# A change to a kernel

A Trainium2 kernel in raw Bass. Each change is traced through the code before it is run; then its result is given, and at the end why.

## The inputs

The reference program's inputs, by name, type and shape:

~~~text
L0_attn_a_x: float32 [16, 256, 128]
L0_attn_a_w_qkv: float32 [384, 128]
L0_attn_a_b_qkv: float32 [384]
L0_attn_a_w_out: float32 [128, 128]
L0_attn_a_b_out: float32 [128]
L0_attn_a_omega: float32 [2, 16, 8, 32]
L0_attn_a_quad_nodes: float32 [2]
L0_attn_a_quad_weights: float32 [2]
L0_attn_b_ln_g: float32 [128]
L0_attn_b_ln_b: float32 [128]
L0_attn_b_in_proj_w: float32 [512, 128]
L0_attn_b_conv_w: float32 [256, 1, 4]
L0_attn_b_conv_b: float32 [256]
L0_attn_b_x_proj_w: float32 [40, 256]
L0_attn_b_dt_proj_w: float32 [256, 8]
L0_attn_b_dt_proj_b: float32 [256]
L0_attn_b_A_log: float32 [256, 16]
L0_attn_b_D: float32 [256]
L0_attn_b_out_proj_w: float32 [128, 256]
L0_attn_b_glu_w: float32 [256, 128]
L0_attn_b_glu_b: float32 [256]
L0_ffn_w_gate: float32 [352, 128]
L0_ffn_w_up: float32 [352, 128]
L0_ffn_w_down: float32 [128, 352]
~~~

## The kernel

This version passes the check below. Parts that the changes do not touch are left out, as marked.

~~~python
from contextlib import ExitStack
from copy import copy
import concourse.bass as bass
from concourse import mybir
ALU = mybir.AluOpType
ACT = mybir.ActivationFunctionType
AXIS = mybir.AxisListType
F32 = mybir.dt.float32
BF16 = mybir.dt.bfloat16
U32 = mybir.dt.uint32
P = 128
C = 128
BATCH, SEQ = 16, 256
SEQS = 2
TILES = SEQS * SEQ // P
TOK = SEQS * SEQ
GROUPS = BATCH // SEQS
HEADS, HD = 16, 8
NODES, FEAT = 2, 32
PAIRS = HEADS // 2
PH = NODES * FEAT
HALF = HEADS // 2
CE = HD + 1
CR = HALF * CE
CHUNKS = SEQ // P
HID = 352
FP4_BLOCK = 16
HCH = [(0, 128), (128, 128), (256, 96)]
INNER, STATES, TAPS, RANK = 256, 16, 4, 8
DT = INNER // P
SLOTS = SEQS * PAIRS
PARTS = 3
BC = 2 * STATES
LN_EPS = 1e-5
EXP_LOW, EXP_HIGH = 2.0611536224385579e-09, 4.8516519540979028e+08
EXPONENT = 0x7F800000
ROUND = 1.5 * 2.0 ** 22
STATE_BUFFERS = 3
S_BUFFERS = 3
QKV_BANKS = [2, 3, 1, 0]
assert SLOTS == STATES
class Group:
    def __init__(self, register, offset):
        self.register, self.offset = register, offset
    def times(self, factor, plus):
        constant = self.offset * factor + plus
        return constant if self.register is None else self.register * factor + constant
class Turn:
    def __init__(self, register, i):
        offset = 0 if register is not None else i
        self.new, self.mid, self.old = [Group(register, offset - k) for k in range(3)]
        self.is_first = i == 0
        self.is_draining = i == GROUPS
        self.is_last = i == GROUPS + 1
        self.has_new = i < GROUPS
        self.has_mid = 1 <= i <= GROUPS
        self.has_old = i >= 2
class Events:
    def __init__(self, sem, per_group, unit):
        self.sem, self.per_group, self.unit = sem, per_group, unit
    def at(self, group, n):
        return group.times(self.per_group * self.unit, (2 * self.per_group + n) * self.unit)
def build(nc, x_in, w_qkv_t, b_qkv, w_out_t, b_out, omega_t, nodes, weights, ln_g, ln_b, in_wx_t,
# ... lines 64 to 66 left out
    def sb(name, shape, dtype=F32):
        return ctx.enter_context(nc.sbuf_tensor(name, shape, dtype))
    def sem(name):
        return ctx.enter_context(nc.semaphore(name))
    every_event = []
    def events(name, per_group, unit=1):
        e = Events(sem(name), per_group, unit)
        every_event.append(e)
        return e
    with ctx:
        bank = ctx.enter_context(nc.psum_tensor("bank", [P, 8, 512], F32))
# ... lines 78 to 170 left out
        scaled = sem("weights_scaled")
        class Norm:
            def __init__(self, name):
                self.stats = sb(name + "_stats", [P, TILES, 6])
                self.mean_var = sb(name + "_mv", [P, TILES, 2])
                self.rstd = sb(name + "_rstd", [P, TILES])
                self.counted = events(name + "_counted", 1)
                self.var = events(name + "_var", 1)
                self.eps = events(name + "_eps", 1)
                self.dev = events(name + "_rstd_ready", 1)
                self.normed = events(name + "_normed", TILES)
        class Quant:
            def __init__(self, name, n, rounded, magic):
                self.n, self.blocks = n, n // FP4_BLOCK
                self.scale = sb(name + "_scale", [P, self.blocks])
                self.inv = sb(name + "_inv", [P, self.blocks])
                self.rounded = rounded[:, 0:n]
                self.magic = magic[:, 0:n]
        class Ffn:
            def __init__(self, name, first_bank, result):
                self.bank = first_bank
                self.out = result
                self.reused = True
                self.norm = Norm(name + "_ln")
                self.xq = sb(name + "_xq", [P, TILES * C])
                self.xqt = sb(name + "_xqt", [P, TOK])
                rounded = sb(name + "_rounded", [P, 2 * HID])
                magic = sb(name + "_magic", [P, 2 * HID])
                self.quant_x = Quant(name + "_qx", TILES * C, rounded, magic)
                self.tanh = self.h = self.hq = sb(name + "_h", [P, 2, HID])
                self.ht = sb(name + "_ht", [P, 2, 3, P])
                self.quant_h = Quant(name + "_qh", 2 * HID, rounded, magic)
                self.steps = events(name + "_vector_steps", 7 + 2 * 7)
                self.x_rounded = events(name + "_x_rounded", 1)
                self.xq_done = events(name + "_xq", 1)
                self.xt_ps = events(name + "_xt_in_psum", 1)
                self.xt = events(name + "_xt", 1)
                self.gates_ps = events(name + "_gates_in_psum", 2)
                self.gu_ps = events(name + "_gate_up_in_psum", 2)
                self.tanh_done = events(name + "_tanh", 2)
                self.gu_used = events(name + "_gate_up_used", 2)
                self.h_lifted = events(name + "_h_plus_magic", 2)
                self.h_rounded = events(name + "_h_rounded", 2)
                self.hq_done = events(name + "_hq", 2)
                self.ht_ps = events(name + "_ht_in_psum", 2)
                self.ht_done = events(name + "_ht", 2)
                self.down_ps = events(name + "_down_in_psum", 2)
                self.result = events(name + "_result", 2)
        norm_a = Norm("a_ln")
        norm_o = Norm("b_outer_ln")
        norm_i = Norm("b_inner_ln")
        ffn_a = Ffn("a_ffn", 0, bank[:, 2:4, HID:HID + C])
        ffn_b = Ffn("b_ffn", 4, bank[:, 6, 0:2 * C].rearrange("p (t c) -> p t c", c=C))
        ffn_b_aside = copy(ffn_b)
        ffn_b_aside.bank, ffn_b_aside.out = ffn_a.bank, ffn_a.out
        ffn_b_last = copy(ffn_b_aside)
        ffn_b_last.tanh = ffn_b_last.h = ffn_b_last.hq = ffn_a.h
        ffn_b_last.ht, ffn_b_last.quant_h, ffn_b_last.reused = ffn_a.ht, ffn_a.quant_h, False
        late = Group(None, GROUPS - 2)
        x_loaded = events("x_loaded", 1, 16)
        stored = events("stored", 1, 16)
        residual = events("a_residual_plus_bias", 1)
        xnt_ps = events("a_xnt_in_psum", 1)
        xnt = events("a_xnt", 1)
        qkv_ps = events("a_qkv_in_psum", TILES)
        qk_done = events("a_qk_biased", TILES)
        v_done = events("a_v_biased", TILES)
        squared = events("a_squared", 1)
        sumsq = events("a_sum_of_squares", 1)
        sumsq_max = events("a_sum_guarded", 1)
        norm_log = events("a_log_of_sum", 1)
        rnorm_rough = events("a_rnorm_before_newton", 1)
        newton = events("a_newton_steps", 3)
        rnorm_done = events("a_rnorm", 1)
        zn_done = events("a_zn", SEQS)
        znt_ps = events("a_znt_in_psum", SEQS)
        znt_done = events("a_znt", SEQS)
        proj_ps = events("a_proj_in_psum", SLOTS)
        exp_done = events("a_exp", SLOTS)
        sq_done = events("a_proj_squared", SLOTS)
        clipped = events("a_exp_clipped", SLOTS)
        feat_done = events("a_features", SLOTS)
        s_ps = events("a_scores_in_psum", SLOTS)
        s_diag_done = events("a_scores_masked", SLOTS)
        s_cross_done = events("a_scores_cross", SLOTS)
        ctx_ps = events("a_context_in_psum", SLOTS)
        ctx_t_done = events("a_context_t", SEQS)
        ctx_tok_ps = events("a_context_by_token_in_psum", SEQS)
        den_steps = events("a_denominator_steps", 2 * SEQS)
        att_done = events("a_attention", SEQS)
        att_t_ps = events("a_attention_t_in_psum", 1)
        att_t_done = events("a_attention_t", 1)
        proj_out_ps = events("a_out_proj_in_psum", 1)
        x1_done = events("a_x1", 1)
        xskip_done = events("b_x_plus_skip", 1)
        xnt_b_ps = events("b_xnt_in_psum", 1)
        xnt_b_done = events("b_xnt", 1)
        xp_ps = events("b_x_in_psum", DT)
        tapped_done = events("b_x_times_taps", DT)
        conv_steps = events("b_conv_sums", DT * (TAPS - 1))
        half_x_done = events("b_half_x", DT)
        tanh_x_done = events("b_tanh_x", DT)
        u_done = events("b_u", DT)
        z_ps = events("b_z_in_psum", DT)
# ... lines 275 to 309 left out
        def tiles_of(dram, group):
            start = group.times(TILES, 0)
            rows = dram[start:start + TILES] if group.register is None else dram[bass.ds(start, TILES)]
            return rows.rearrange("j p c -> p j c")
        def turns(engine, body):
            body(Turn(None, 0))
            body(Turn(None, 1))
            with engine.Fori(2, GROUPS) as i:
                body(Turn(i, 2))
            body(Turn(None, GROUPS))
            body(Turn(None, GROUPS + 1))
        carried = sem("waits_carried")
        def carry_wait(engine):
            engine.sem_inc(carried, 1)
        block = ctx.enter_context(nc.Block())
        @block.sync
        def _(sp):
# ... lines 327 to 333 left out
            for e in every_event:
                if e is not x_loaded:
                    sp.sem_inc(e.sem, 2 * e.per_group * e.unit)
            sp.dma_start(wnat[:, 0:2 * P].rearrange("p (k c) -> p k c", k=2),
# ... lines 338 to 345 left out
            def load_x(group):
                sp.wait_ge(norm_a.normed.sem, norm_a.normed.at(group, 0))
                carry_wait(sp)
                sp.wait_ge(residual.sem, residual.at(group, 0))
                carry_wait(sp)
                sp.dma_start(xa[:], tiles_of(x_tiles, group)).then_inc(x_loaded.sem, 16)
            def load(dst, src):
                sp.dma_start(dst, src).then_inc(loaded, 16)
# ... lines 354 to 369 left out
            def store_out(group):
                sp.wait_ge(ffn_b.result.sem, ffn_b.result.at(group, 2))
                carry_wait(sp)
                sp.dma_start(tiles_of(out_tiles, group), x4[:]).then_inc(stored.sem, 16)
# ... lines 374 to 382 left out
        def _(pool):
# ... lines 384 to 429 left out
            def scale_hidden(f, group, pair):
                q = f.quant_h
                pool.wait_ge(f.h_lifted.sem, f.h_lifted.at(group, pair + 1))
                pool.tensor_tensor(q.rounded, q.rounded, q.magic, ALU.subtract).then_inc(
                    f.h_rounded.sem, 1)
                pool.wait_ge(f.h_rounded.sem, f.h_rounded.at(group, pair + 1))
                pool.wait_ge(f.ht_ps.sem, f.ht_ps.at(group, pair))
                pool.tensor_tensor(
                    blocks(f.hq[:].rearrange("p t n -> p (t n)")),
                    blocks(q.rounded), across(q.scale[:], q.blocks), ALU.mult).then_inc(
                        f.hq_done.sem, 1)
            def read_out(group, s):
                pool.wait_ge(state_done.sem, state_done.at(group, s + 1))
# ... lines 443 to 448 left out
            def attention_rest(turn, k):
                new, mid = turn.new, turn.mid
                if turn.has_new and k == 0:
                    deviation(norm_a, new)
                if turn.has_mid and k == 2:
                    deviation(ffn_a.norm, mid)
                if turn.has_new and k == 3:
                    if turn.is_first:
                        pool.wait_ge(loaded, 16 * LOADS)
                    pool.wait_ge(x_loaded.sem, x_loaded.at(new, 1))
                    pool.wait_ge(x1_done.sem, x1_done.at(mid, 1))
                    pool.tensor_tensor(
                        xab[:], xa[:], bout[:].unsqueeze(1).broadcast_to([P, TILES, C]), ALU.add
                    ).then_inc(residual.sem, 1)
                if turn.has_mid and k in (8, 12):
                    scale_hidden(ffn_a, mid, (k - 8) // 4)
                if turn.is_last and k in (2, 6):
                    scale_hidden(ffn_b_aside, late, (k - 2) // 4)
                if turn.has_new and k == 9:
                    pool.wait_ge(rnorm_rough.sem, rnorm_rough.at(new, 1))
                    pool.tensor_tensor(newton_t[:], rnorm[:], rnorm[:], ALU.mult).then_inc(
                        newton.sem, 1)
                    pool.wait_ge(newton.sem, newton.at(new, 1))
                    pool.tensor_tensor(newton_t[:], newton_t[:], sumsq_qk[:], ALU.mult).then_inc(
                        newton.sem, 1)
                    pool.wait_ge(newton.sem, newton.at(new, 2))
                    carry_wait(pool)
                    pool.tensor_scalar(newton_t[:], newton_t[:], -0.5, 1.5, ALU.mult, ALU.add
                                       ).then_inc(newton.sem, 1)
                    pool.wait_ge(newton.sem, newton.at(new, 3))
                    pool.tensor_tensor(rnorm[:], rnorm[:], newton_t[:], ALU.mult).then_inc(
                        rnorm_done.sem, 1)
                if turn.has_mid and k == 15:
                    deviation(norm_o, mid)
# ... lines 483 to 547 left out
            def body(turn):
# ... lines 549 to 554 left out
                if turn.is_last:
                    scale_hidden(ffn_b, turn.old, 0)
                    scale_hidden(ffn_b_last, turn.old, 1)
            turns(pool, body)
        @block.scalar
        def _(act):
            def features_in(ga, s):
                act.wait_ge(proj_ps.sem, proj_ps.at(ga, s + 1))
                act.wait_ge(feat_done.sem, feat_done.at(ga, s - 1))
                act.activation(expf[:, s % 2], bank[:, 0], ACT.Exp,
                                           bias=minus_s[:], scale=root2s[:]).then_inc(
                                               exp_done.sem, 1)
                act.activation(sqf[:, s % 2], bank[:, 0], ACT.Square).then_inc(sq_done.sem, 1)
# ... lines 568 to 577 left out
            def c_out(gb, s):
                act.wait_ge(bc_ps.sem, bc_ps.at(gb, s + 1))
                act.wait_ge(read_done.sem, read_done.at(gb, max(s + 1 - STATE_BUFFERS, 0)))
                act.activation(c_row[:, s % STATE_BUFFERS], bank[:, 5], ACT.Copy).then_inc(c_row_done.sem, 1)
            def cross(ga, s):
                act.wait_ge(s_diag_done.sem, s_diag_done.at(ga, s + 1))
                act.wait_ge(ctx_ps.sem, ctx_ps.at(ga, max(s + 1 - S_BUFFERS, 0)))
                act.activation(s_sb[:, s % S_BUFFERS, :, P:SEQ], bank[:, 1:3, P:SEQ], ACT.Copy).then_inc(
                    s_cross_done.sem, 1)
            def context_t(group, b):
                act.wait_ge(ctx_ps.sem, ctx_ps.at(group, PAIRS * (b + 1)))
                act.wait_ge(ctx_tok_ps.sem, ctx_tok_ps.at(group, b))
                act.activation(ctx_t[:], bank[0:CR, 3], ACT.Copy).then_inc(ctx_t_done.sem, 1)
            def ffn_tanh(f, group, pair):
                act.wait_ge(f.gates_ps.sem, f.gates_ps.at(group, pair + 1))
                if f.reused:
                    act.wait_ge(f.gu_used.sem, f.gu_used.at(group, pair))
                act.activation(f.tanh[:], bank[:, f.bank:f.bank + 2, 0:HID], ACT.Tanh, scale=0.5
                               ).then_inc(f.tanh_done.sem, 1)
            def ffn_ht(f, group, pair):
                act.wait_ge(f.ht_ps.sem, f.ht_ps.at(group, pair + 1))
                act.activation(
                    f.ht[:, :, 0:2], bank[:, f.bank:f.bank + 2, 0:2 * P].rearrange(
                        "p b (k t) -> p b k t", t=P), ACT.Copy)
                act.activation(f.ht[0:96, :, 2], bank[0:96, f.bank:f.bank + 2, 2 * P:3 * P],
                               ACT.Copy).then_inc(f.ht_done.sem, 1)
            def attention_rest(turn, k):
                new, mid = turn.new, turn.mid
                if turn.has_mid and k == 0:
                    act.wait_ge(att_t_ps.sem, att_t_ps.at(mid, 1))
                    act.activation(att_t[:], bank[:, 0], ACT.Copy).then_inc(att_t_done.sem, 1)
                if turn.has_new and k == 2:
                    act.wait_ge(xnt_ps.sem, xnt_ps.at(new, 1))
                    act.activation(xnt_a[:], bank[:, 0], ACT.Copy).then_inc(xnt.sem, 1)
                if turn.has_new and k == 4:
                    for t in range(TILES):
                        act.wait_ge(qkv_ps.sem, qkv_ps.at(new, t + 1))
                        act.activation(qk[:, t], bank[:, QKV_BANKS[t], 0:2 * C], ACT.Copy
                                       ).then_inc(qk_done.sem, 1)
                        act.activation(
                            vext[:, t].rearrange("p g (h e) -> p g h e", e=CR + CE)[:, :, :, 0:HD],
                            bank[:, QKV_BANKS[t], 2 * C:3 * C].rearrange(
                                "p (g h d) -> p g h d", g=2, d=HD), ACT.Copy).then_inc(
                                    v_done.sem, 1)
                if turn.has_new and k == 5:
                    act.wait_ge(qk_done.sem, qk_done.at(new, TILES))
                    act.activation(qk_sq[:].rearrange("p k t -> p (k t)"),
                                   qk[:].rearrange("p t c -> p (t c)"), ACT.Square).then_inc(squared.sem, 1)
                if turn.has_mid and k == 5:
                    act.wait_ge(ffn_a.xt_ps.sem, ffn_a.xt_ps.at(mid, 1))
                    act.activation(ffn_a.xqt[:], bank[:, 0], ACT.Copy).then_inc(ffn_a.xt.sem, 1)
                if turn.has_mid and k in (6, 11):
                    ffn_tanh(ffn_a, mid, (k - 6) // 5)
                if turn.is_last and k in (0, 5):
                    ffn_tanh(ffn_b_aside, late, k // 5)
                if turn.is_last and k in (3, 7):
                    ffn_ht(ffn_b_aside, late, (k - 3) // 4)
                if turn.has_new and k == 7:
                    act.wait_ge(sumsq_max.sem, sumsq_max.at(new, 1))
                    act.activation(rnorm[:], sumsq_qk[:], ACT.Ln).then_inc(norm_log.sem, 1)
                    act.wait_ge(norm_log.sem, norm_log.at(new, 1))
                    act.activation(rnorm[:], rnorm[:], ACT.Exp, scale=-0.5).then_inc(
                        rnorm_rough.sem, 1)
                if turn.has_new and k == 12:
                    for b in range(SEQS):
                        act.wait_ge(znt_ps.sem, znt_ps.at(new, b + 1))
                        act.activation(
                            znt[:, b], bank[:, 3].rearrange("p (k t) -> p k t", k=2), ACT.Copy
                        ).then_inc(znt_done.sem, 1)
                if turn.has_mid and k in (9, 13):
                    ffn_ht(ffn_a, mid, (k - 9) // 4)
            def mixer_rest(turn, k):
                mid, old = turn.mid, turn.old
                if turn.is_first and k == 1:
                    act.wait_ge(loaded, 16 * LOADS)
                    act.activation(neg_a[:], neg_a[:], ACT.Exp).then_inc(exp_a, 1)
                if turn.is_first and k == DERIVED:
                    act.wait_ge(turned, 1)
                    act.activation(wgate[:], bank[:, 4, 0:HID], ACT.Copy).then_inc(copied, 1)
                    act.activation(wup[:], bank[:, 5, 0:HID], ACT.Copy).then_inc(copied, 1)
                    act.activation(wdown[:, 0:2], bank[:, 6, 0:2 * P].rearrange("p (k c) -> p k c", c=P),
                                   ACT.Copy, scale=0.5).then_inc(copied, 1)
                    act.activation(wdown[0:96, 2], bank[0:96, 6, 2 * P:3 * P], ACT.Copy, scale=0.5
                                   ).then_inc(copied, 1)
                if turn.has_old and k == 1:
                    act.wait_ge(mix_ps.sem, mix_ps.at(old, 1))
                    act.activation(mix_t[:], bank[:, 6], ACT.Gelu).then_inc(gelu_done.sem, 1)
                if turn.has_mid and k == 2:
                    act.wait_ge(xnt_b_ps.sem, xnt_b_ps.at(mid, 1))
                    act.activation(
                        xnt_b[:], bank[:, 4], ACT.Identity, scale=lng[:], bias=lnb[:]).then_inc(xnt_b_done.sem, 1)
                if turn.has_old and k == 2:
                    act.wait_ge(glu_ps.sem, glu_ps.at(old, 1))
                    act.activation(gate_t, bank[:, 7], ACT.Tanh, scale=0.5, bias=bglu[:, 1:2]
                                   ).then_inc(gate_tanh_done.sem, 1)
                if turn.has_mid and k in (3, 4):
                    c = k - 3
                    act.wait_ge(xp_ps.sem, xp_ps.at(mid, c + 1))
                    act.wait_ge(y_ps.sem, y_ps.at(turn.old, STATES))
                    for t in range(TAPS):
                        last = act.activation(tapped[t][:, c], bank[:, 4 + c], ACT.Identity,
                                              scale=convw[:, c, t:t + 1])
                    last.then_inc(tapped_done.sem, 1)
                if turn.has_mid and k in (5, 6):
                    c = k - 5
                    act.wait_ge(conv_steps.sem, conv_steps.at(mid, (TAPS - 1) * (c + 1)))
                    act.activation(half_x[:, c], tapped[TAPS - 1][:, c], ACT.Identity, scale=0.5,
                                   bias=convb[:, c:c + 1]).then_inc(half_x_done.sem, 1)
                    act.activation(tanh_x[:, c], tapped[TAPS - 1][:, c], ACT.Tanh, scale=0.5,
                                   bias=convb[:, c:c + 1]).then_inc(tanh_x_done.sem, 1)
                if turn.has_mid and k == 5:
                    for c in range(DT):
                        act.wait_ge(z_ps.sem, z_ps.at(mid, c + 1))
                        act.activation(tanh_z[:, c], bank[:, 4 + c], ACT.Tanh, scale=0.5
                                       ).then_inc(tanh_z_done.sem, 1)
                if turn.has_mid and k == 9:
                    act.wait_ge(xdbl_ps.sem, xdbl_ps.at(mid, 1))
# ... lines 695 to 703 left out
                if turn.has_old and not turn.is_draining and not turn.is_last and k in (7, 12):
                    ffn_tanh(ffn_b, old, (k - 7) // 5)
                if turn.has_mid and k == 12:
                    act.wait_ge(dt_abs_done.sem, dt_abs_done.at(mid, DT))
# ... lines 708 to 712 left out
                if turn.has_old and k == 6:
                    act.wait_ge(ffn_b.xt_ps.sem, ffn_b.xt_ps.at(old, 1))
                    act.activation(ffn_b.xqt[:], bank[:, 6], ACT.Copy).then_inc(ffn_b.xt.sem, 1)
            def body(turn):
                if turn.has_mid:
# ... lines 718 to 725 left out
                for k in range(SLOTS):
                    if turn.has_new and k + 1 < SLOTS:
                        features_in(turn.new, k + 1)
                    if (turn.has_old and not turn.is_draining and not turn.is_last
                            and k in (11, 15)):
                        ffn_ht(ffn_b, turn.old, (k - 11) // 4)
                    if turn.has_new:
                        if k == PAIRS + 1:
# ... lines 734 to 739 left out
                if turn.is_last:
                    for pair, f in enumerate((ffn_b, ffn_b_last)):
                        ffn_tanh(f, turn.old, pair)
                    for pair, f in enumerate((ffn_b, ffn_b_last)):
                        ffn_ht(f, turn.old, pair)
            turns(act, body)
        @block.vector
        def _(dve):
# ... lines 748 to 790 left out
            def normalise(norm, group, src, dst):
                dve.wait_ge(norm.dev.sem, norm.dev.at(group, 1))
                for t in range(TILES):
                    dve.tensor_scalar(
                        dst[:, t], src[:, t], norm.mean_var[:, t, 0:1], norm.rstd[:, t:t + 1],
                        ALU.subtract, ALU.mult).then_inc(norm.normed.sem, 1)
            def round_start(f, group, q, values, guard, n):
                step = f.steps
                dve.tensor_reduce(q.scale[:], blocks(values), AXIS.X, ALU.max,
                                  apply_absolute_value=True).then_inc(step.sem, 1)
# ... lines 801 to 808 left out
            def round_end(f, group, q, values, n):
                step = f.steps
                dve.wait_ge(step.sem, step.at(group, n + 4))
                dve.tensor_scalar(q.magic.bitcast(U32), values.bitcast(U32), EXPONENT, None,
# ... lines 813 to 818 left out
            def ffn_normalise(f, group, src):
                normalise(f.norm, group, src, f.xq[:].rearrange("p (t c) -> p t c", c=C))
            def ffn_input_start(f, group):
                dve.wait_ge(f.norm.normed.sem, f.norm.normed.at(group, TILES))
                round_start(f, group, f.quant_x, f.xq[:], 1e-12, 0)
            def ffn_input_end(f, group):
                q = f.quant_x
                round_end(f, group, q, f.xq[:], 0).then_inc(f.steps.sem, 1)
                dve.wait_ge(f.steps.sem, f.steps.at(group, 7))
                dve.tensor_tensor(q.rounded, q.rounded, q.magic, ALU.subtract).then_inc(
                    f.x_rounded.sem, 1)
# ... lines 830 to 833 left out
            def hidden_start(f, group, pair):
                dve.wait_ge(f.tanh_done.sem, f.tanh_done.at(group, pair + 1))
                dve.scalar_tensor_tensor(
                    f.h[:], f.tanh[:], 1.0, bank[:, f.bank:f.bank + 2, 0:HID], ALU.add,
                    ALU.mult).then_inc(f.steps.sem, 1)
                dve.wait_ge(f.steps.sem, f.steps.at(group, 7 + 7 * pair + 1))
                dve.wait_ge(f.gu_ps.sem, f.gu_ps.at(group, pair + 1))
                dve.tensor_tensor(f.h[:], f.h[:], bank[:, f.bank + 2:f.bank + 4, 0:HID], ALU.mult
                                  ).then_inc(f.gu_used.sem, 1)
                dve.wait_ge(f.gu_used.sem, f.gu_used.at(group, pair + 1))
                if f.reused:
                    dve.wait_ge(f.hq_done.sem, f.hq_done.at(group, pair))
                round_start(f, group, f.quant_h, f.h[:].rearrange("p t n -> p (t n)"), 2e-12,
                            8 + 7 * pair)
            def hidden_end(f, group, pair):
                round_end(f, group, f.quant_h, f.h[:].rearrange("p t n -> p (t n)"), 8 + 7 * pair
                          ).then_inc(f.h_lifted.sem, 1)
            def ffn_result(f, group, pair, x_src, dst):
                dve.wait_ge(f.down_ps.sem, f.down_ps.at(group, pair + 1))
                tiles = slice(2 * pair, 2 * pair + 2)
                dve.tensor_tensor(
                    dst[:, tiles], f.out, x_src[:, tiles], ALU.add).then_inc(f.result.sem, 1)
            def features(ga, s):
                dve.wait_ge(exp_done.sem, exp_done.at(ga, s + 1))
# ... lines 858 to 865 left out
            def drive(gb, s):
                dve.wait_ge(bc_ps.sem, bc_ps.at(gb, s + 1))
                dve.wait_ge(read_done.sem, read_done.at(gb, max(s + 1 - STATE_BUFFERS, 0)))
                dve.tensor_tensor(
                    state[:, s % STATE_BUFFERS], dtu[:], bank[:, 4].unsqueeze(1).broadcast_to([P, DT, TOK]),
                    ALU.mult).then_inc(drive_done.sem, 1)
# ... lines 872 to 899 left out
            def attention_rest(turn, k):
                new, mid = turn.new, turn.mid
                if turn.has_new and k == 0:
                    dve.wait_ge(x_loaded.sem, x_loaded.at(new, 1))
                    statistics(norm_a, new, xa)
                if turn.has_new and k == 1:
                    dve.wait_ge(att_t_ps.sem, att_t_ps.at(mid, 1))
                    normalise(norm_a, new, xa, xn_a)
                if turn.has_mid and k == 2:
                    dve.wait_ge(proj_out_ps.sem, proj_out_ps.at(mid, 1))
                    dve.wait_ge(residual.sem, residual.at(mid, 1))
                    dve.wait_ge(xskip_done.sem, xskip_done.at(mid, 0))
                    dve.tensor_tensor(x1[:], bank[:, 1].rearrange("p (t c) -> p t c", c=C),
                                      xab[:], ALU.add).then_inc(x1_done.sem, 1)
                    dve.wait_ge(x1_done.sem, x1_done.at(mid, 1))
                    statistics(ffn_a.norm, mid, x1)
                if turn.has_mid and k == 3:
                    ffn_normalise(ffn_a, mid, x1)
                    ffn_input_start(ffn_a, mid)
                if turn.has_mid and k == 4:
                    ffn_input_end(ffn_a, mid)
                if turn.has_new and k == 6:
                    dve.wait_ge(squared.sem, squared.at(new, 1))
                    dve.tensor_reduce(
                        sumsq_qk[:], qk_sq[:].rearrange("p k (h d) -> p (k h) d", d=HD), AXIS.X,
                        ALU.add).then_inc(sumsq.sem, 1)
                    dve.wait_ge(sumsq.sem, sumsq.at(new, 1))
                    dve.tensor_scalar(sumsq_qk[:], sumsq_qk[:], 1e-24, None, ALU.max).then_inc(
                        sumsq_max.sem, 1)
                if turn.has_mid and k in (7, 11):
                    hidden_start(ffn_a, mid, (k - 7) // 4)
                if turn.has_mid and k in (8, 12):
                    hidden_end(ffn_a, mid, (k - 8) // 4)
                if turn.has_new and k == 10:
                    dve.wait_ge(rnorm_done.sem, rnorm_done.at(new, 1))
                    for b in range(SEQS):
                        rows = slice(CHUNKS * b, CHUNKS * (b + 1))
                        cols = slice(CHUNKS * 2 * HEADS * b, CHUNKS * 2 * HEADS * (b + 1))
                        v = qk[:, rows].rearrange("p t (h d) -> p (t h) d", d=HD)
                        dve.tensor_tensor(
                            v, v, rnorm[:, cols].unsqueeze(2).broadcast_to(
                                [P, CHUNKS * 2 * HEADS, HD]), ALU.mult).then_inc(zn_done.sem, 1)
                if turn.is_last and k in (1, 5):
                    hidden_start(ffn_b_aside, late, (k - 1) // 4)
                if turn.is_last and k in (2, 6):
                    hidden_end(ffn_b_aside, late, (k - 2) // 4)
                if turn.is_last and k in (5, 8):
                    ffn_result(ffn_b_aside, late, (k - 5) // 3, x3, x4)
                if turn.has_mid and k in (11, 14):
                    ffn_result(ffn_a, mid, (k - 11) // 3, x1, x2)
                if turn.has_mid and k == 15:
                    dve.wait_ge(ffn_a.result.sem, ffn_a.result.at(mid, 2))
                    statistics(norm_o, mid, x2)
            def mixer_rest_early(turn, k):
# ... lines 954 to 969 left out
            def mixer_rest(turn, k):
                mid, old = turn.mid, turn.old
                if turn.is_first and k < DERIVED:
                    round_weights(k)
                if turn.is_first and k == DERIVED:
                    dve.wait_ge(loaded, 16 * LOADS)
                    dve.tensor_scalar(convb[:], convb[:], 0.5, None, ALU.mult).then_inc(scaled, 1)
                    dve.tensor_scalar(wmix[:], wmix[:], 0.5, None, ALU.mult).then_inc(scaled, 1)
                    dve.tensor_scalar(bglu[:, 1:2], bglu[:, 1:2], 0.5, None, ALU.mult).then_inc(scaled, 1)
                    dve.wait_ge(exp_a, 1)
                    dve.tensor_scalar(neg_a[:], neg_a[:], -1.0, None, ALU.mult).then_inc(scaled, 1)
                if turn.has_old and k == 0:
                    dve.wait_ge(y_ps.sem, y_ps.at(old, STATES))
                    for c in range(DT):
                        dve.scalar_tensor_tensor(
                            y[:, c], u[:, c], dskip[:, c:c + 1], bank[:, 6 + c], ALU.mult, ALU.add
                        ).then_inc(y_skip_done.sem, 1)
                if turn.has_mid and k == 0:
                    normalise(norm_o, mid, x2, skip)
                    dve.wait_ge(norm_o.normed.sem, norm_o.normed.at(mid, TILES))
                    statistics(norm_i, mid, skip)
                if turn.has_mid and k == 1:
                    normalise(norm_i, mid, skip, xn_b)
                if turn.has_mid and k == 6:
                    for c in range(DT):
                        dve.wait_ge(tanh_z_done.sem, tanh_z_done.at(mid, c + 1))
                        dve.scalar_tensor_tensor(silu_z[:, c], tanh_z[:, c], 1.0, bank[:, 4 + c],
                                                 ALU.add, ALU.mult).then_inc(silu_z_done.sem, 1)
                    for c in range(DT):
                        dve.wait_ge(half_x_done.sem, half_x_done.at(mid, c + 1))
                        dve.wait_ge(tanh_x_done.sem, tanh_x_done.at(mid, c + 1))
                        dve.scalar_tensor_tensor(u[:, c], tanh_x[:, c], 1.0, half_x[:, c],
                                                 ALU.add, ALU.mult).then_inc(u_done.sem, 1)
                if turn.has_old and k == 4:
                    ffn_normalise(ffn_b, old, x3)
                    ffn_input_start(ffn_b, old)
                if turn.has_old and k == 5:
                    ffn_input_end(ffn_b, old)
                if turn.is_draining or turn.is_last:
                    return
                if turn.has_old and k in (8, 12):
                    hidden_start(ffn_b, old, (k - 8) // 4)
                if turn.has_old and k in (9, 13):
                    hidden_end(ffn_b, old, (k - 9) // 4)
                if turn.has_old and k in (11, 15):
                    ffn_result(ffn_b, old, (k - 11) // 4, x3, x4)
            def body(turn):
# ... lines 1017 to 1039 left out
                if turn.is_last:
                    for pair, f in enumerate((ffn_b, ffn_b_last)):
                        hidden_start(f, turn.old, pair)
                        hidden_end(f, turn.old, pair)
                    for pair, f in enumerate((ffn_b, ffn_b_last)):
                        ffn_result(f, turn.old, pair, x3, x4)
            turns(dve, body)
        @block.tensor
        def _(pe):
            pe.wait_ge(built, BUILT)
            pe.wait_ge(attention_loaded, 16 * ATTENTION_LOADS)
            def transpose_tiles(dst, src):
                for t in range(TILES):
                    last = pe.transpose(dst[:, t * P:(t + 1) * P], src[:, t], ident[:])
                return last
            def project(ga, s):
                b, j = divmod(s, PAIRS)
                pe.wait_ge(znt_done.sem, znt_done.at(ga, b + 1))
                pe.wait_ge(sq_done.sem, sq_done.at(ga, s))
                pe.matmul(bank[:, 0], omega[:, j], znt[:, b], start=True, stop=True).then_inc(
                    proj_ps.sem, 1)
# ... lines 1061 to 1072 left out
            def context(ga, s, heads):
# ... lines 1074 to 1078 left out
                for h in heads:
# ... lines 1080 to 1082 left out
                    pe.matmul(o, vext[:, CHUNKS * b, half, columns], s_sb[:, s % S_BUFFERS, h, 0:SEQ],
                              start=(head == 0), stop=False)
                    last = pe.matmul(o[:, P:], vext[:, CHUNKS * b + 1, half, columns],
                                     s_sb[:, s % S_BUFFERS, h, SEQ:], start=False,
                                     stop=(head == HALF - 1))
                if 1 in heads:
# ... lines 1089 to 1098 left out
            def spread_bc(gb, s):
                pe.wait_ge(drive_done.sem, drive_done.at(gb, s))
                pe.wait_ge(c_row_done.sem, c_row_done.at(gb, s))
                pe.matmul(bank[:, 4], spread[:, s], bc_parts[:], start=True, stop=True)
                pe.matmul(bank[:, 5], spread[:, STATES + s], bc_parts[:], start=True,
                                   stop=True).then_inc(bc_ps.sem, 1)
            def sum_states(gb, s):
                if s == 0:
                    if gb.register is None and gb.offset == GROUPS - 1:
                        pe.wait_ge(ffn_b.xt.sem, ffn_b.xt.at(gb, 0))
                    else:
                        pe.wait_ge(ffn_b.result.sem, ffn_b.result.at(gb, 0))
                    pe.wait_ge(dt_pos_done.sem, dt_pos_done.at(gb, DT))
                pe.wait_ge(read_done.sem, read_done.at(gb, s + 1))
                for k in range(DT):
                    last = pe.matmul(bank[:, 6 + k], ident[:], read[:, s % STATE_BUFFERS, k],
                                     start=(s == 0), stop=(s == STATES - 1))
                last.then_inc(y_ps.sem, 1)
            def gates(f, group, pair):
                for t in range(2):
                    tile = f.xqt[:, (2 * pair + t) * P:(2 * pair + t + 1) * P]
                    last = pe.matmul(bank[:, f.bank + t, 0:HID], tile, wgate[:], start=True,
                                     stop=True)
                last.then_inc(f.gates_ps.sem, 1)
            def ups(f, group, pair):
                if f.reused:
                    pe.wait_ge(f.gu_used.sem, f.gu_used.at(group, pair))
                for t in range(2):
                    tile = f.xqt[:, (2 * pair + t) * P:(2 * pair + t + 1) * P]
                    last = pe.matmul(bank[:, f.bank + 2 + t, 0:HID], tile, wup[:], start=True,
                                     stop=True)
                last.then_inc(f.gu_ps.sem, 1)
            def hidden_t(f, group, pair):
                pe.wait_ge(f.hq_done.sem, f.hq_done.at(group, pair + 1))
                for t in range(2):
                    for k, (c0, size) in enumerate(HCH):
                        last = pe.transpose(bank[0:size, f.bank + t, k * P:(k + 1) * P],
                                            f.hq[:, t, c0:c0 + size], ident[:])
                last.then_inc(f.ht_ps.sem, 1)
            def down(f, group, pair):
                pe.wait_ge(f.ht_done.sem, f.ht_done.at(group, pair + 1))
                if f.reused:
                    pe.wait_ge(f.result.sem, f.result.at(group, pair))
                for t in range(2):
                    for k, (c0, size) in enumerate(HCH):
                        last = pe.matmul(f.out[:, t],
                                         f.ht[0:size, t, k], wdown[0:size, k],
                                         start=(k == 0), stop=(k == 2))
                last.then_inc(f.down_ps.sem, 1)
            def attention_rest(turn, k):
                new, mid = turn.new, turn.mid
                if turn.has_mid and k == 0:
                    pe.wait_ge(att_done.sem, att_done.at(mid, SEQS))
                    transpose_tiles(bank[:, 0], att).then_inc(att_t_ps.sem, 1)
                if turn.has_mid and k == 1:
                    pe.wait_ge(att_t_done.sem, att_t_done.at(mid, 1))
                    for t in range(TILES):
                        last = pe.matmul(bank[:, 1, t * C:(t + 1) * C], att_t[:, t * P:(t + 1) * P],
                                         wout[:], start=True, stop=True)
                    last.then_inc(proj_out_ps.sem, 1)
                if turn.has_new and k == 2:
                    pe.wait_ge(norm_a.normed.sem, norm_a.normed.at(new, TILES))
                    transpose_tiles(bank[:, 0], xn_a).then_inc(xnt_ps.sem, 1)
                if turn.has_new and k == 3:
                    pe.wait_ge(xnt.sem, xnt.at(new, 1))
                    for t in range(TILES):
                        if QKV_BANKS[t] == 1:
                            pe.wait_ge(x1_done.sem, x1_done.at(mid, 1))
                        pe.matmul(bank[:, QKV_BANKS[t], 0:3 * C], ones[:], bqkv[:], start=True,
                                  stop=False)
                        pe.matmul(bank[:, QKV_BANKS[t], 0:3 * C], xnt_a[:, t * P:(t + 1) * P],
                                  wqkv[:], start=False, stop=True).then_inc(qkv_ps.sem, 1)
                if turn.has_new and k == 5:
                    pe.wait_ge(v_done.sem, v_done.at(new, TILES))
                if turn.has_mid and k == 5:
                    pe.wait_ge(ffn_a.xq_done.sem, ffn_a.xq_done.at(mid, 1))
                    transpose_tiles(bank[:, 0], ffn_a.xq[:].rearrange(
                        "p (t c) -> p t c", c=C)).then_inc(ffn_a.xt_ps.sem, 1)
                if turn.has_mid and k == 6:
                    pe.wait_ge(ffn_a.xt.sem, ffn_a.xt.at(mid, 1))
                    gates(ffn_a, mid, 0)
                    ups(ffn_a, mid, 0)
                if turn.is_last and k == 0:
                    gates(ffn_b_aside, late, 0)
                    ups(ffn_b_aside, late, 0)
                if turn.is_last and k in (3, 7):
                    hidden_t(ffn_b_aside, late, (k - 3) // 4)
                if turn.is_last and k in (4, 8):
                    down(ffn_b_aside, late, (k - 4) // 4)
                if turn.is_last and k == 4:
                    gates(ffn_b_aside, late, 1)
                if turn.is_last and k == 3:
                    ups(ffn_b_aside, late, 1)
                if turn.has_mid and k in (9, 13):
                    hidden_t(ffn_a, mid, (k - 9) // 4)
                if turn.has_mid and k in (10, 14):
                    down(ffn_a, mid, (k - 10) // 4)
                if turn.has_mid and k == 10:
                    gates(ffn_a, mid, 1)
                if turn.has_mid and k == 9:
                    ups(ffn_a, mid, 1)
                if turn.has_new and k == 12:
                    pe.wait_ge(ffn_a.gu_used.sem, ffn_a.gu_used.at(mid, 2))
                    pe.wait_ge(ffn_a.result.sem, ffn_a.result.at(mid, 1))
                    for b in range(SEQS):
                        pe.wait_ge(zn_done.sem, zn_done.at(new, b + 1))
                        pe.wait_ge(znt_done.sem, znt_done.at(new, b))
                        for part in range(2):
                            for t in range(CHUNKS):
                                last = pe.transpose(
                                    bank[:, 3, (CHUNKS * part + t) * P:(CHUNKS * part + t + 1) * P],
                                    qk[:, CHUNKS * b + t, part * C:(part + 1) * C], ident[:])
                        last.then_inc(znt_ps.sem, 1)
            def mixer_rest(turn, k):
                mid, old = turn.mid, turn.old
                if turn.is_first and k == DERIVED:
                    pe.wait_ge(derived, DERIVED)
                    for w in range(2):
                        for h, (c0, size) in enumerate(HCH):
                            pe.transpose(bank[:, 4 + w, c0:c0 + size],
                                         wnat[0:size, (3 * w + h) * P:(3 * w + h + 1) * P],
                                         ident[0:size, 0:size])
                    for h, (c0, size) in enumerate(HCH):
                        last = pe.transpose(bank[0:size, 6, h * P:(h + 1) * P],
                                            wnat[:, 6 * P + c0:6 * P + c0 + size], ident[:])
                    last.then_inc(turned, 1)
                if turn.is_first and k == DERIVED + 1:
                    pe.wait_ge(scaled, 4)
                    pe.wait_ge(copied, 4)
                if turn.has_old and k == 1:
                    pe.wait_ge(y_skip_done.sem, y_skip_done.at(old, 1))
                    for c in range(DT):
                        pe.wait_ge(y_done.sem, y_done.at(old, c + 1))
                        last = pe.matmul(bank[:, 6], wmix[:, c], y[:, c], start=(c == 0),
                                         stop=(c == DT - 1))
                    last.then_inc(mix_ps.sem, 1)
                if turn.has_mid and k == 2:
                    pe.wait_ge(norm_i.normed.sem, norm_i.normed.at(mid, TILES))
                    transpose_tiles(bank[:, 4], xn_b).then_inc(xnt_b_ps.sem, 1)
                if turn.has_old and k == 2:
                    pe.wait_ge(gelu_done.sem, gelu_done.at(old, 1))
# ... lines 1240 to 1253 left out
                        pe.wait_ge(tapped_done.sem, tapped_done.at(mid, c + 1))
                        pe.matmul(bank[:, 4 + c], wz[:, c * P:(c + 1) * P], xnt_b[:], start=True,
                                  stop=True).then_inc(z_ps.sem, 1)
                if turn.has_mid and k == 9:
                    pe.wait_ge(u_done.sem, u_done.at(mid, DT))
                    if not turn.is_draining:
                        pe.wait_ge(ffn_b.gu_used.sem, ffn_b.gu_used.at(old, 1))
                    for c in range(DT):
                        last = pe.matmul(bank[0:PARTS * BC + RANK, 7], wx[:, c], u[:, c],
                                         start=(c == 0), stop=(c == DT - 1))
                    last.then_inc(xdbl_ps.sem, 1)
                if turn.has_mid and k in (10, 11):
                    c = k - 10
                    pe.wait_ge(xdbl_done.sem, xdbl_done.at(mid, 1))
                    pe.wait_ge(dt_pos_done.sem, dt_pos_done.at(mid, c))
                    pe.matmul(bank[:, 7], wdt[96:96 + RANK, c * P:(c + 1) * P],
                              xdbl[96:96 + RANK], start=True, stop=True).then_inc(dt_ps.sem, 1)
                if turn.has_old and k == 6:
                    pe.wait_ge(ffn_b.xq_done.sem, ffn_b.xq_done.at(old, 1))
                    transpose_tiles(bank[:, 6], ffn_b.xq[:].rearrange(
                        "p (t c) -> p t c", c=C)).then_inc(ffn_b.xt_ps.sem, 1)
                if turn.is_draining or turn.is_last:
                    return
                if turn.has_old and k == 7:
                    pe.wait_ge(ffn_b.xt.sem, ffn_b.xt.at(old, 1))
                    if turn.has_mid:
                        pe.wait_ge(silu_z_done.sem, silu_z_done.at(mid, DT))
                    gates(ffn_b, old, 0)
                    ups(ffn_b, old, 0)
                if turn.has_old and k in (11, 15):
                    down(ffn_b, old, (k - 11) // 4)
                if turn.has_old and k == 11:
                    gates(ffn_b, old, 1)
                if turn.has_old and k == 12:
                    if turn.has_mid:
                        pe.wait_ge(dt_pos_done.sem, dt_pos_done.at(mid, DT))
                    pe.wait_ge(ffn_b.result.sem, ffn_b.result.at(old, 1))
                    ups(ffn_b, old, 1)
            def body(turn):
                new, mid, old = turn.new, turn.mid, turn.old
                if turn.has_mid:
                    context_by_token(turn.mid, 1)
                for k in range(SLOTS):
                    if turn.has_old:
                        if k + 1 < SLOTS:
                            spread_bc(old, k + 1)
                        if k > 1:
                            sum_states(old, k - 2)
                    attention_rest(turn, k)
                if turn.has_new:
                    project(new, 0)
                if turn.has_old:
                    sum_states(old, STATES - 2)
                    sum_states(old, STATES - 1)
                if turn.has_new:
                    pe.wait_ge(ffn_a.result.sem, ffn_a.result.at(new, 0))
                for k in range(SLOTS):
                    if turn.has_new:
                        if k + 1 < SLOTS:
                            project(new, k + 1)
                        if k > 1:
                            context(new, k - 2, [0])
                        scores(new, k, [0])
                    if (turn.has_old and not turn.is_draining and not turn.is_last
                            and k in (11, 15)):
                        hidden_t(ffn_b, old, (k - 11) // 4)
                    if turn.has_new:
                        if k > 1:
                            context(new, k - 2, [1])
                        scores(new, k, [1])
                        if k == PAIRS + 1:
                            context_by_token(new, 0)
                    mixer_rest(turn, k)
                if turn.has_mid:
                    pe.wait_ge(spread_built, 1)
                    pe.wait_ge(parts_done.sem, parts_done.at(mid, 1))
                    if turn.is_draining:
                        pe.wait_ge(silu_z_done.sem, silu_z_done.at(mid, DT))
                    else:
                        pe.wait_ge(ffn_b.ht_done.sem, ffn_b.ht_done.at(old, 2))
                    spread_bc(mid, 0)
                if turn.has_new:
                    context(new, SLOTS - 2, [0, 1])
                    context(new, SLOTS - 1, [0, 1])
                if turn.is_last:
                    pe.wait_ge(ffn_b.xt.sem, ffn_b.xt.at(old, 1))
                    for pair, f in enumerate((ffn_b, ffn_b_last)):
                        gates(f, old, pair)
                        ups(f, old, pair)
                    for pair, f in enumerate((ffn_b, ffn_b_last)):
                        hidden_t(f, old, pair)
                        down(f, old, pair)
            turns(pe, body)
def blocks(values):
    return values.rearrange("p (b e) -> p b e", e=FP4_BLOCK)
def across(scales, n):
    return scales.unsqueeze(2).broadcast_to([P, n, FP4_BLOCK])
ATTENTION_LOADS = 5
LOADS = 16
BUILT = 9 + 2 + 3 + 3 + 2 + 1
DERIVED = 9
def kernel(**inputs):
    import numpy as np
    import concourse.bacc as bacc
    from concourse.bass_utils import run_bass_kernel_spmd
    nc = bacc.Bacc("TRN2", target_bir_lowering=False, num_devices=1)
    a = {k: np.asarray(v) for k, v in inputs.items()}
    A, B, F = "L0_attn_a_", "L0_attn_b_", "L0_ffn_"
    def head_pairs(omega):
        t = omega.transpose(1, 2, 0, 3).reshape(HEADS, HD, PH)
        laid = np.zeros((HEADS, HD, PAIRS, 2, PH), omega.dtype)
        for h in range(HEADS):
            laid[h, :, h // 2, h % 2] = t[h]
        return laid.reshape(HEADS * HD, PAIRS, 2 * PH)
    def columns(v):
        return v.reshape(-1, P).T
    layout = {
# ... lines 1371 to 1376 left out
        "nodes": np.tile(np.repeat(a[A + "quad_nodes"], FEAT), 2)[:, None],
        "weights": np.tile(np.repeat(a[A + "quad_weights"], FEAT), 2)[:, None],
# ... lines 1379 to 1397 left out
    for name, value in layout.items():
        value = np.ascontiguousarray(value)
        arrays[name + "_dram"] = value
        args.append(nc.dram_tensor(name + "_dram", value.shape, mybir.dt.from_np(value.dtype),
                                   kind="ExternalInput").ap())
    args.append(nc.dram_tensor("out_dram", (BATCH, SEQ, C), F32, kind="ExternalOutput").ap())
# ... lines 1404 to 1406 left out
~~~

## The check

Each version is built for the chip and then run in the instruction-level simulator with its race detector on. The run must end, and the outputs must be finite and agree with the reference within bounds. A version can fail by a data race, a semaphore race, a deadlock, NaN or inf, wrong values, a read of memory that it has not written, or a refusal by the build. The simulator fills memory that was never written with NaN and refuses most reads of bytes that still belong to an earlier tile. The race detector takes semaphore waits and drains, with what follows from them, as order. Queue order serves between TensorE's matmuls and transposes, except in the row-tile case below; on another engine it does not order a compute instruction's write after an earlier compute instruction's read, whatever the distance. It also counts as data races, when nothing orders them, two engines on one PSUM bank and 32-partition quadrant, reads included; two matmuls from different row tiles of one tiling mode into one bank and quadrant; and two Pool instructions in which different Q7 cores both read or both write the same 16 partitions, the cores being counted from each operand's start partition. A wait on an engine's compute instruction covers its earlier compute instructions. Most reads of SBUF or PSUM bytes last written under another tensor's name are refused, padding included.

## Change 1, to the kernel above

~~~diff
--- before.py
+++ after.py
@@ -626,8 +626,8 @@
                 if turn.has_mid and k == 5:
                     act.wait_ge(ffn_a.xt_ps.sem, ffn_a.xt_ps.at(mid, 1))
                     act.activation(ffn_a.xqt[:], bank[:, 0], ACT.Copy).then_inc(ffn_a.xt.sem, 1)
-                if turn.has_mid and k in (6, 11):
-                    ffn_tanh(ffn_a, mid, (k - 6) // 5)
+                if turn.has_mid and k in (6, 10):
+                    ffn_tanh(ffn_a, mid, (k - 6) // 4)
                 if turn.is_last and k in (0, 5):
                     ffn_tanh(ffn_b_aside, late, k // 5)
                 if turn.is_last and k in (3, 7):
@@ -644,8 +644,8 @@
                         act.activation(
                             znt[:, b], bank[:, 3].rearrange("p (k t) -> p k t", k=2), ACT.Copy
                         ).then_inc(znt_done.sem, 1)
-                if turn.has_mid and k in (9, 13):
-                    ffn_ht(ffn_a, mid, (k - 9) // 4)
+                if turn.has_mid and k in (10, 14):
+                    ffn_ht(ffn_a, mid, (k - 10) // 4)
             def mixer_rest(turn, k):
                 mid, old = turn.mid, turn.old
                 if turn.is_first and k == 1:
@@ -1189,8 +1189,6 @@
                     gates(ffn_b_aside, late, 1)
                 if turn.is_last and k == 3:
                     ups(ffn_b_aside, late, 1)
-                if turn.has_mid and k in (9, 13):
-                    hidden_t(ffn_a, mid, (k - 9) // 4)
                 if turn.has_mid and k in (10, 14):
                     down(ffn_a, mid, (k - 10) // 4)
                 if turn.has_mid and k == 10:
@@ -1297,6 +1295,9 @@
                     if turn.has_old:
                         if k + 1 < SLOTS:
                             spread_bc(old, k + 1)
+                    if turn.has_mid and k in (10, 14):
+                        hidden_t(ffn_a, mid, (k - 10) // 4)
+                    if turn.has_old:
                         if k > 1:
                             sum_states(old, k - 2)
                     attention_rest(turn, k)
~~~

### Trace

1. The diff, hunk by hunk.
- Hunk 1 (scalar `attention_rest`): `ffn_tanh(ffn_a, mid, pair)` goes from k = 6, 11 to k = 6, 10. It reads banks 0 and 1, writes `ffn_a.h`, waits on `gates_ps` and `gu_used`, and increments `tanh_done`.
- Hunk 2 (scalar `attention_rest`): `ffn_ht(ffn_a, mid, pair)` goes from k = 9, 13 to k = 10, 14. It reads banks 0 and 1, writes `ffn_a.ht`, waits on `ht_ps`, and increments `ht_done`.
- Hunk 3 (tensor `attention_rest`): `hidden_t(ffn_a, ...)` is removed from k = 9, 13. It waits on `hq_done`, writes banks 0 and 1, and increments `ht_ps`.
- Hunk 4 (tensor `body`, first k loop): `hidden_t(ffn_a, ...)` is put at k = 10, 14, between `spread_bc(old, k + 1)` and `sum_states(old, k - 2)`, ahead of `attention_rest(turn, k)`. The `if turn.has_old` is repeated for `sum_states`.

2. Indices. Tanh: (6-6)//4 = 0 and (10-6)//4 = 1. Ht: (10-10)//4 = 0 and (14-10)//4 = 1. `hidden_t`: 0 and 1. Each pair still happens once per group, so the totals of `tanh_done`, `ht_done` and `ht_ps` stay at 2 per group.

3. Semaphore values for the first group that reaches this code. Turn 0 has `has_mid` false, so none of the moved lines run. Turn 1 is `Turn(None, 1)`, whose mid has register None and offset 0. `Events.at` gives `(2 * per_group + n) * unit`, which for per_group 2 is 4 + n. The sync engine seeds each such semaphore with 2 * 2 = 4. So `gates_ps.at(mid, 1)` = 5, `gates_ps.at(mid, 2)` = 6, `ht_ps.at(mid, 1)` = 5, `ht_done.at(mid, 1)` = 5, `hq_done.at(mid, 1)` = 5.

4. PE in turn 1, in program order around the change.
- k = 6: `gates(ffn_a, mid, 0)` takes `gates_ps` to 5; `ups(ffn_a, mid, 0)` takes `gu_ps` to 5.
- k = 9: `ups(ffn_a, mid, 1)` waits `gu_used.at(mid, 1)` = 5 and writes banks 2 and 3. It used to come after `hidden_t` pair 0 in the text (`k in (9, 13)` stood above `k == 9`... the next step checks this).
- k = 10: new `hidden_t` pair 0 waits `hq_done` >= 5 and takes `ht_ps` to 5; turn 1 has no old, so no `sum_states`. Then `attention_rest(turn, 10)`: first `down(ffn_a, mid, 0)`, whose first line is `pe.wait_ge(f.ht_done.sem, f.ht_done.at(group, pair + 1))`, that is `ht_done` >= 5; after it `gates(ffn_a, mid, 1)`, which takes `gates_ps` to 6.

5. The text order at k = 9 is `hidden_t` under `k in (9, 13)`, then `down` and `gates` tests, then `ups` under `k == 9`. So `ups` pair 1 did follow `hidden_t` pair 0, and now precedes it. Does `ups` need anything from `hidden_t`? It carries its own wait: `if f.reused: pe.wait_ge(f.gu_used.sem, ...)`, and `ffn_a.reused` is True. DVE increments `gu_used` after reading banks 2 and 3, so the overwrite is ordered. It closes.

6. Does the moved `hidden_t` overwrite banks 0 and 1 too early? It waits on `hq_done`, which Pool increments after `h_lifted`, which DVE reaches after `gu_used` and hence after reading banks 0 and 1 in `scalar_tensor_tensor`; that read follows `tanh_done`. Both readers of the gates are ordered before the transposes. No conflict on those banks.

7. ACT in turn 1, `attention_rest(turn, 10)`. Which moved call is first in the text? `if turn.has_mid and k in (6, 10): ffn_tanh(...)` stands above `if turn.has_mid and k in (10, 14): ffn_ht(...)`, both in one function called with k = 10. So the queue holds tanh pair 1, then ht pair 0. Before the change, ht pair 0 was at k = 9 and tanh pair 1 at k = 11, the other order.

8. Can tanh pair 1 proceed without ht pair 0? `ffn_tanh(ffn_a, mid, 1)` begins with `act.wait_ge(f.gates_ps.sem, f.gates_ps.at(group, pair + 1))`, needing `gates_ps` >= 6. The value is 5 from pair 0. Who brings the sixth? Only `gates(ffn_a, mid, 1)`, at k = 10 on PE, as every printed `gates` on `ffn_a` shows; `ffn_b_aside` and the copies share `ffn_b`'s events, since `copy` is shallow and taken of `ffn_b`, and so do not feed `ffn_a.gates_ps`.

9. PE executes its stream in order, with the semaphore wait of `down` pair 0 in front of `gates` pair 1. The wait needs `ht_done` = 5. `ht_done` of `ffn_a` is incremented only in `ffn_ht` with f = `ffn_a`, so by the ACT instruction of pair 0. The Trainium skill's TensorE page lets only LDWEIGHTS be pulled ahead of in-flight matmuls, with MATMULs in program order, so `gates` pair 1 does not slip past a blocked `down`. ACT is a strict FIFO by the same page, so ht pair 0 does not slip past the blocked tanh.

10. The cycle: ACT tanh(1) needs `gates_ps` 6 from PE gates(1); gates(1) is behind PE down(0), which needs `ht_done` 5 from ACT ht(0); ht(0) is behind ACT tanh(1). Could the pre-increment of 4 satisfy either? 4 plus pair 0's increment gives 5 for `gates_ps`, short of 6, and `ht_done` is 4, short of 5. Nothing else closes the gap, so the cycle holds at every timing.

11. Remaining places. DVE k = 11 `hidden_start(ffn_a, mid, 1)` needs `tanh_done` 6 and also stalls. `scale_hidden` pair 0 at k = 8 waits `ht_ps.at(mid, 0)` = 4, satisfied by the seed; pair 1 at k = 12 waits 5, which PE supplies. In later turns `hidden_t` sits between `spread_bc` and `sum_states`, whose banks 4 to 7 are disjoint from banks 0 and 1; those turns are not reached. The bodies of ACT and DVE are partly left out, but one call of scalar `attention_rest` emits both calls in the printed order.

12. Weighing. Could an earlier fault be reported? Up to k = 10 of turn 1 the only altered orders are those of steps 5 and 6, both closed by `gu_used` and `hq_done`. No shape, operand or memory changed, so the build has nothing new to refuse on legality. The circular wait is certain in turn 1 whatever the schedule, and is met first. The forecast is a hang between ACT and PE.

Verdict before the run: it deadlocks (chance of passing: 2 in 100).

### Result

The version deadlocked.

~~~text
DeadlockException: Deadlock detected!
simulate(): machine quiescent with 7 timeline(s) still parked — deadlock:
  Core 0: ACT waits for PE, PE waits for ACT.
  The program has branches, so an instruction said to be still to come may never run.
  Core 0: ACT is stuck at I-1060 (EventSemaphore, just before kernel.py:595): a_ffn_gates_in_psum (Sem136) is 5 and must be >= 6. PE I-4072 (Matmult, kernel.py:1120) would add 1, but comes 8 instructions after I-4064, where PE is stuck; 4 more instructions would add to it.
  Core 0: PE is stuck at I-4064 (EventSemaphore, just before kernel.py:1144): a_ffn_ht (Sem144) is 4 and must be >= 5. ACT I-1064 (Activation, kernel.py:602) would add 1, but comes 3 instructions after I-1060, where ACT is stuck; 5 more instructions would add to it.
  Core 0: PL is stuck at I-356 (TensorTensor, kernel.py:433): a_ffn_h_plus_magic (Sem140) is 5 and must be >= 6. DVE I-2244 (TensorTensor, kernel.py:818) would add 1, but comes 11 instructions after I-2224, where DVE is stuck; 4 more instructions would add to it.
  Core 0: SP is stuck at I-234 (EventSemaphore): a_ln_normed (Sem115) is 16 and must be >= 20. DVE I-2503 (TensorScalarPtr, kernel.py:794) would add 1, but comes 162 instructions after I-2224, where DVE is stuck; 3 more instructions would add to it.
  Core 0: DVE is stuck at I-2224 (TensorScalarPtr, kernel.py:836): a_ffn_tanh (Sem138) is 5 and must be >= 6. ACT I-1061 (Activation, kernel.py:595) would add 1, but comes 1 instruction after I-1060, where ACT is stuck; 4 more instructions would add to it.
~~~

## Trying a fix

Step 10 found this cycle: ACT at line 595 waits for a_ffn_gates_in_psum 6 (it is 5), PE at line 1144 for a_ffn_ht 5 (it is 4). Step 7's text order sets it off, so ffn_ht must precede ffn_tanh at k = 10.

~~~diff
--- before.py
+++ after.py
@@ -627,4 +627,6 @@
                     act.wait_ge(ffn_a.xt_ps.sem, ffn_a.xt_ps.at(mid, 1))
                     act.activation(ffn_a.xqt[:], bank[:, 0], ACT.Copy).then_inc(ffn_a.xt.sem, 1)
+                if turn.has_mid and k in (10, 14):
+                    ffn_ht(ffn_a, mid, (k - 10) // 4)
                 if turn.has_mid and k in (6, 10):
                     ffn_tanh(ffn_a, mid, (k - 6) // 4)
@@ -645,6 +647,4 @@
                             znt[:, b], bank[:, 3].rearrange("p (k t) -> p k t", k=2), ACT.Copy
                         ).then_inc(znt_done.sem, 1)
-                if turn.has_mid and k in (10, 14):
-                    ffn_ht(ffn_a, mid, (k - 10) // 4)
             def mixer_rest(turn, k):
                 mid, old = turn.mid, turn.old
~~~

ht pair 0 now needs only hidden_t pair 0, so down and gates pair 1 follow and release tanh pair 1. PE reads hq before gates pair 1, which orders tanh's overwrite. All slots and counts of the change stay. The remaining risk is a second cycle in later turns, where hidden_t now waits ahead of sum_states; it needs hq_done from Pool's k = 8 and 12, likely fed by earlier sums. Chance of passing: 91 in 100.

The patched version passed the check.

The run confirms that the cycle is gone, in the later turns too, and finds no race; the patched version was not run on a chip. The patch cures the fault by order alone: no wait is added and the change's iterations all stay. It gives up only the text order of tanh pair 1 ahead of ht pair 0. Tanh back at k = 11 would also follow ht pair 0. The forecast's "likely fed by earlier sums" guessed at left-out lines.

## Why change 1 failed

In-order queues decide the case: the Trainium skill's TensorE page makes ACT strict FIFO and keeps MATMULs in program order. Nothing behind a blocked wait can supply the count which that wait needs. Before the change, `ffn_ht` at k = 9 stood ahead of tanh at k = 11. The unpatched cycle would hang on a chip too (not run), since it holds at any timing.

The trace in hindsight. Step 10 decided it, on the queue order found in step 7 and the counts in steps 8 and 9. The message bears out those counts and the DVE stall that step 11 gave. Steps 5 and 6 closed the early `ups` and the transposes into banks 0 and 1; for the later turns step 11 compared only the banks, not the waits. The failing run never reached the later turns, but the patched version keeps those moves and passes. Step 11 noted that ACT's `body` is partly left out; the stall at the tanh, with the pair 0 `ffn_ht` activation behind it, bears out the printed order.

To carry over. When calls for two pipelined pairs move into the same iteration of an in-order engine, read their text order there. Check whether the first one's wait is fed by an engine that is itself waiting, directly or through others, for the second.
